# Expert phase: order of the gated-activation transpose within the TensorE trip, and the semaphores that gate the overflow path

A Trainium2 kernel in raw Bass, reviewed for correctness before it was run.

## The reference

~~~python
import numpy as np
import jax
import jax.numpy as jnp
def _softmax(x, axis=-1):
    return jax.nn.softmax(x, axis=axis)
def _gelu(x):
    return jax.nn.gelu(x, approximate=True)
def _silu(x):
    return jax.nn.silu(x)
def _sigmoid(x):
    return jax.nn.sigmoid(x)
def _layernorm(x, axis=-1, eps=1e-05):
    m = jnp.mean(x, axis=axis, keepdims=True)
    v = jnp.var(x, axis=axis, keepdims=True)
    return (x - m) / jnp.sqrt(v + eps)
def _scatter_add(tgt, idx, src, axis=0):
    return tgt.at[idx].add(src)
def _segment_sum(src, seg, n):
    return jax.ops.segment_sum(src, seg, n)
kernel_name = 'mk_perceiver_d1_seqx_r2_b8b0c0'
def setup_inputs(seed: int=0):
    np.random.seed(seed)
    _w = jnp.asarray
    def _rec_inputs():
        import jax
        import jax.numpy as jnp
        _rk = jax.random.key(seed)
        x = 7.22e-05 + 1 * jax.random.normal(jax.random.fold_in(_rk, 1), (32, 32, 512), jnp.float32)
        _lenS = 32 - jax.random.randint(jax.random.fold_in(_rk, 7), (32,), 0, max(1, 32 // 4) + 1, jnp.int32)
        _lenS2 = 257 - jax.random.randint(jax.random.fold_in(_rk, 8), (32,), 0, max(1, 257 // 4) + 1, jnp.int32)
        _ctx_1024P = jax.random.normal(jax.random.fold_in(_rk, 11), (32, 16, 512), jnp.float32)
        _ctx_1024c = jax.random.dirichlet(jax.random.fold_in(_rk, 511), 0.3 * jnp.ones((16,), jnp.float32), (32, 257))
        _ctx_1024t = jnp.einsum('bsk,bkd->bsd', _ctx_1024c, _ctx_1024P)
        _ctx_1024t = _ctx_1024t * jax.lax.rsqrt(jnp.mean(jnp.square(_ctx_1024t)) + 1e-12) * 0.953939
        ctx_1024 = 4.13588e-05 + 0.999923 * (_ctx_1024t + 0.3 * jax.random.normal(jax.random.fold_in(_rk, 611), (32, 257, 512), jnp.float32))
        return (x, ctx_1024)
    x, ctx_1024 = _rec_inputs()
    def _L0_xattn_setup():
        import jax, jax.numpy as jnp
        import numpy as np
        NUM_HEADS = 16
        def _split_heads(x):
            B, S, D = x.shape
            return x.reshape(B, S, NUM_HEADS, D // NUM_HEADS).transpose(0, 2, 1, 3)
        key = jax.random.key(seed)
        kq, kk, kv = jax.random.split(key, 3)
        B, S, D = (4, 1024, 512)
        return {'queries': jax.random.normal(kq, (B, S, D), dtype=jnp.float32), 'keys': jax.random.normal(kk, (B, S, D), dtype=jnp.float32), 'values': jax.random.normal(kv, (B, S, D), dtype=jnp.float32)}
    _L0_xattn_all = _L0_xattn_setup()
    _L0_xattn_in = {k: v for k, v in _L0_xattn_all.items() if k in ()}
    del _L0_xattn_all
    def _L0_attn_setup():
        import jax, jax.numpy as jnp
        import numpy as np
        NUM_HEADS = 16
        PAD_ID = 0.0
        key = jax.random.key(seed)
        ks = jax.random.split(key, 9)
        B, T, C = (2, 1024, 512)
        x = jax.random.normal(ks[0], (B, T, C), dtype=jnp.float32)
        lim = (6.0 / (C + C)) ** 0.5
        def w(k):
            return jax.random.uniform(k, (C, C), dtype=jnp.float32, minval=-lim, maxval=lim)
        def b(k):
            return jax.random.uniform(k, (C,), dtype=jnp.float32)
        return {'x': x, 'wq_w': w(ks[1]), 'wq_b': b(ks[2]), 'wk_w': w(ks[3]), 'wk_b': b(ks[4]), 'wv_w': w(ks[5]), 'wv_b': b(ks[6]), 'wo_w': w(ks[7]), 'wo_b': b(ks[8])}
    _L0_attn_all = _L0_attn_setup()
    _L0_attn_in = {k: v for k, v in _L0_attn_all.items() if k in ('wq_w', 'wq_b', 'wk_w', 'wk_b', 'wv_w', 'wv_b', 'wo_w', 'wo_b')}
    del _L0_attn_all
    def _L0_ffn_setup():
        import jax, jax.numpy as jnp
        import numpy as np
        TOPK = 8
        NUM_EXPERTS = 64
        FFN = 1536
        CAPACITY = 160
        def _swiglu(x, w1, w2):
            h = x @ w1.T
            x1, x2 = jnp.split(h, 2, axis=-1)
            return x1 * jax.nn.silu(x2) @ w2.T
        key = jax.random.key(seed)
        ks = jax.random.split(key, 6)
        B, S, H = (1, 256, 512)
        scale = 0.02
        return {'hidden_states': jax.random.normal(ks[0], (B, S, H), jnp.float32), 'wg': jax.random.normal(ks[1], (NUM_EXPERTS, H), jnp.float32) * scale, 'shared_w1': jax.random.normal(ks[2], (2 * FFN, H), jnp.float32) * scale, 'shared_w2': jax.random.normal(ks[3], (H, FFN), jnp.float32) * scale, 'expert_w1': jax.random.normal(ks[4], (NUM_EXPERTS, 2 * FFN, H), jnp.float32) * scale, 'expert_w2': jax.random.normal(ks[5], (NUM_EXPERTS, H, FFN), jnp.float32) * scale}
    _L0_ffn_all = _L0_ffn_setup()
    _L0_ffn_in = {k: v for k, v in _L0_ffn_all.items() if k in ('wg', 'shared_w1', 'shared_w2', 'expert_w1', 'expert_w2')}
    del _L0_ffn_all
    return {'x': x, 'ctx_1024': ctx_1024, 'L0_attn_wq_w': _L0_attn_in['wq_w'], 'L0_attn_wq_b': _L0_attn_in['wq_b'], 'L0_attn_wk_w': _L0_attn_in['wk_w'], 'L0_attn_wk_b': _L0_attn_in['wk_b'], 'L0_attn_wv_w': _L0_attn_in['wv_w'], 'L0_attn_wv_b': _L0_attn_in['wv_b'], 'L0_attn_wo_w': _L0_attn_in['wo_w'], 'L0_attn_wo_b': _L0_attn_in['wo_b'], 'L0_ffn_wg': _L0_ffn_in['wg'], 'L0_ffn_shared_w1': _L0_ffn_in['shared_w1'], 'L0_ffn_shared_w2': _L0_ffn_in['shared_w2'], 'L0_ffn_expert_w1': _L0_ffn_in['expert_w1'], 'L0_ffn_expert_w2': _L0_ffn_in['expert_w2']}
def reference(x, ctx_1024, L0_attn_wq_w, L0_attn_wq_b, L0_attn_wk_w, L0_attn_wk_b, L0_attn_wv_w, L0_attn_wv_b, L0_attn_wo_w, L0_attn_wo_b, L0_ffn_wg, L0_ffn_shared_w1, L0_ffn_shared_w2, L0_ffn_expert_w1, L0_ffn_expert_w2):
    import jax
    import jax.numpy as jnp
    def _L0_xattn_ref(queries, keys, values):
        import jax, jax.numpy as jnp
        import numpy as np
        NUM_HEADS = 16
        def _split_heads(x):
            B, S, D = x.shape
            return x.reshape(B, S, NUM_HEADS, D // NUM_HEADS).transpose(0, 2, 1, 3)
        q = _split_heads(queries)
        k = _split_heads(keys)
        v = _split_heads(values)
        d_k = k.shape[-1]
        scale = 1.0 / jnp.sqrt(jnp.asarray(d_k, dtype=q.dtype))
        scores = jnp.einsum('bhqd,bhkd->bhqk', q, k) * scale
        weights = jax.nn.softmax(scores, axis=-1)
        out = jnp.einsum('bhqk,bhkd->bhqd', weights, v)
        B, H, S, Dh = out.shape
        return out.transpose(0, 2, 1, 3).reshape(B, S, H * Dh)
    def _L0_attn_ref(x, wq_w, wq_b, wk_w, wk_b, wv_w, wv_b, wo_w, wo_b):
        import jax, jax.numpy as jnp
        import numpy as np
        NUM_HEADS = 16
        PAD_ID = 0.0
        B, T, C = x.shape
        H = NUM_HEADS
        Dh = C // H
        scale = Dh ** (-0.5)
        q = (x @ wq_w.T + wq_b).reshape(B, T, H, Dh)
        k = (x @ wk_w.T + wk_b).reshape(B, T, H, Dh)
        v = (x @ wv_w.T + wv_b).reshape(B, T, H, Dh)
        scores = jnp.einsum('bthd,bshd->bhts', q, k) * scale
        key_mask = (x[:, :, 0] != PAD_ID)[:, None, None, :]
        scores = jnp.where(key_mask, scores, -jnp.inf)
        attn = jax.nn.softmax(scores, axis=-1)
        out = jnp.einsum('bhts,bshd->bthd', attn, v).reshape(B, T, C)
        return out @ wo_w.T + wo_b
    def _L0_ffn_ref(hidden_states, wg, shared_w1, shared_w2, expert_w1, expert_w2):
        import jax, jax.numpy as jnp
        import numpy as np
        TOPK = 8
        NUM_EXPERTS = 64
        FFN = 1536
        CAPACITY = 160
        def _swiglu(x, w1, w2):
            h = x @ w1.T
            x1, x2 = jnp.split(h, 2, axis=-1)
            return x1 * jax.nn.silu(x2) @ w2.T
        B, S, H = hidden_states.shape
        T = B * S
        x = hidden_states.reshape(T, H)
        shared_out = _swiglu(x, shared_w1, shared_w2)
        logits = x.astype(jnp.float32) @ wg.T
        gates = jax.nn.softmax(logits, axis=-1)
        w_topk, idx_topk = jax.lax.top_k(gates, TOPK)
        denom = jnp.maximum(w_topk.sum(-1, keepdims=True), jnp.finfo(jnp.float32).eps)
        w_topk = w_topk / denom
        A = T * TOPK
        flat_e = idx_topk.reshape(A)
        flat_w = w_topk.reshape(A)
        flat_t = jnp.repeat(jnp.arange(T), TOPK)
        order = jnp.argsort(flat_e)
        se, st, sw = (flat_e[order], flat_t[order], flat_w[order])
        counts = jnp.zeros(NUM_EXPERTS, jnp.int32).at[flat_e].add(1)
        starts = jnp.cumsum(counts) - counts
        rank = jnp.arange(A) - starts[se]
        valid = rank < CAPACITY
        buf = jnp.zeros((NUM_EXPERTS, CAPACITY, H), x.dtype).at[se, rank].set(x[st], mode='drop')
        h = jnp.einsum('ech,efh->ecf', buf, expert_w1)
        x1, x2 = jnp.split(h, 2, axis=-1)
        out = jnp.einsum('ecf,ehf->ech', x1 * jax.nn.silu(x2), expert_w2)
        y = out[se, jnp.clip(rank, 0, CAPACITY - 1)]
        y = jnp.where(valid[:, None], y * sw[:, None].astype(y.dtype), 0.0)
        combined = jnp.zeros((T, H), x.dtype).at[st].add(y)
        return (shared_out + combined).reshape(B, S, H)
    x = x + _L0_xattn_ref(_layernorm(x, axis=-1), ctx_1024, ctx_1024)
    x = x + _L0_attn_ref(_layernorm(x, axis=-1), L0_attn_wq_w, L0_attn_wq_b, L0_attn_wk_w, L0_attn_wk_b, L0_attn_wv_w, L0_attn_wv_b, L0_attn_wo_w, L0_attn_wo_b)
    x = x + _L0_ffn_ref(_layernorm(x, axis=-1), L0_ffn_wg, L0_ffn_shared_w1, L0_ffn_shared_w2, L0_ffn_expert_w1, L0_ffn_expert_w2)
    return x
_drawn_inputs = setup_inputs
def setup_inputs(seed=0):
    import zlib
    import numpy as np
    out = dict(_drawn_inputs(seed))
    spreads = {}
    factors = {'L0_attn_wk_b': 8.0,
     'L0_ffn_wg': 3.093,
     'L0_ffn_expert_w1': 2.722,
     'L0_ffn_expert_w2': 2.721}
    for name, (base, spread) in spreads.items():
        noise = np.random.default_rng([zlib.crc32(name.encode()), seed]).standard_normal(out[name].shape)
        drawn = base * np.exp(spread * noise) if base else spread * noise
        out[name] = jnp.asarray(drawn.astype(out[name].dtype))
    for name, factor in factors.items():
        out[name] = (out[name] * factor).astype(out[name].dtype)
    return out
~~~

## The kernel before

This version passed the check below.

Parts that the change does not touch are left out, as marked.

~~~python
from contextlib import ExitStack
import concourse.bass as bass
from concourse import mybir
F32 = mybir.dt.float32
F32R = mybir.dt.float32r
BF16 = mybir.dt.bfloat16
I32 = mybir.dt.int32
ALU = mybir.AluOpType
ACT = mybir.ActivationFunctionType
AX = mybir.AxisListType
P = 128
B = 32
SQ = 32
SK = 257
D = 512
G = D // P
DH = 32
T = B * SQ
TT = T // P
NE = 64
TOPK = 8
FFN = 1536
J = FFN // P
CAP = 160
CAP2 = CAP - P
UP = 2 * G * P
CW = UP + D
PAIRS = J // 2
LAG = 3
KC = 96
KR = SK - 2 * KC
HALF = T // 2
SCALE = float(DH) ** -0.5
EPS = 1e-5
FEPS = 1.1920928955078125e-07
MASKED = -(2.0 ** 126)
NB = FFN // D
NP = NE * NB
UNIT = G * D
LOW = 3
RING = 8
MORE = 2
HELD = 5
R = RING + MORE
SLOTS = tuple((LOW + 2 + i) % RING for i in range(RING)) + tuple(range(RING, R))
PAIR = 2 * CW
NH = CAP // 32
class Tally:
    def __init__(self, eng, sem):
        self.eng, self.sem, self.n = eng, sem, 0
    def did(self, ins):
        ins.then_inc(self.sem, 1)
        self.n += 1
    def settle(self):
        self.eng.wait_ge(self.sem, self.n)
    def then(self, ins):
        self.did(ins)
# ... lines 58 to 92 left out
def program(nc, x, ctx_k, ctx_v, wq, wk, wv, wo, bq, bk, bv, bo, wg, shared, experts, out):
    root = ExitStack()
    with root:
        def allocator(stack):
            def sb(name, shape, dt=F32):
                return stack.enter_context(nc.sbuf_tensor(name, shape, dt))
            return sb
        def sem(name):
            return root.enter_context(nc.semaphore(name))
        sb = allocator(root)
        ps = root.enter_context(nc.psum_tensor("ps", [P, 8, 512], F32))
        xn_dram = nc.dram_tensor("xn_scratch", [T, D], F32, kind="Internal").ap()
        X = sb("X", [P, TT, D])
# ... lines 106 to 117 left out
        W = sb("W", [P, 4, G, D])
# ... lines 119 to 121 left out
        with ExitStack() as st:
            sb = allocator(st)
            XN = sb("a_XN", [P, TT, D])
            XT = sb("a_XT", [P, G, T])
            K = sb("a_K", [P, 4, G, SK])
            V = sb("a_V", [P, 4, 3, D])
            PR = sb("a_PR", [P, 3, G, SK])
            PTa = sb("a_PTa", [P, 2, 2, G, P])
            PTb = sb("a_PTb", [KR, 2, G, P])
            AT = sb("a_AT", [P, G, T])
# ... lines 132 to 152 left out
            pr_ready = sem("a_pr_ready")
            t_done = sem("a_t_done")
            pta_ready = sem("a_pta_ready")
            ptb_ready = sem("a_ptb_ready")
# ... lines 157 to 197 left out
            def _(pe):
# ... lines 199 to 204 left out
                def scores(b):
# ... lines 206 to 208 left out
                    for g in range(G):
# ... lines 210 to 215 left out
                        if g % 2 == 1:
                            last.then_inc(s_done, 1)
                def turn(b):
                    pe.wait_ge(pr_ready, b + 1)
                    if b >= 1:
                        pe.wait_ge(pta_ready, b)
                        pe.wait_ge(ptb_ready, b)
                    for g in range(G):
                        for k in range(2):
                            pe.transpose(ps[0:KC, 4 + k, g * P:(g + 1) * P], PR[:, b % 3, g, k * KC:(k + 1) * KC], ident[:, :])
                        last = pe.transpose(ps[0:KR, 6, g * P:(g + 1) * P], PR[:, b % 3, g, 2 * KC:SK], ident[:, :])
                    last.then_inc(t_done, 1)
                def values(b):
                    i = b % 4
# ... lines 230 to 234 left out
                    for g in range(G):
                        for k in range(3):
                            for h in range(4):
                                r = slice(32 * h, 32 * h + 32)
                                w = slice(g * P + 32 * h, g * P + 32 * h + 32)
                                v = V[0:KC, i, k, w] if k < 2 else V[0:KR, i, 2, w]
                                q = column(g, h)
                                pt = PTa[0:KC, b % 2, k, g, q] if k < 2 else PTb[:, b % 2, g, q]
                                last = pe.matmul(ps[r, 7, g * SQ:(g + 1) * SQ], v, pt, start=(k == 0), stop=(k == 2),
                                                 skip_group_check=True)
# ... lines 245 to 253 left out
                for b in range(B + 4):
# ... lines 255 to 258 left out
                    if 2 <= b <= B + 1:
                        turn(b - 2)
                    for t in tiles_back(b):
                        turn_back(t)
            @block.scalar
            def _(act):
                copy_tiles(act, ps, XT, small, ln_done, std_ready, xt_psum, xt_copied)
                def copy_turned(b):
                    act.wait_ge(t_done, b + 1)
                    if b >= 2:
                        act.wait_ge(pv_done, b - 1)
                    act.activation(PTa[0:KC, b % 2, :, :, :].rearrange("p k g n -> p (k g n)"),
                                   ps[0:KC, 4:6, :].rearrange("p k n -> p (k n)"), ACT.Copy).then_inc(pta_ready, 1)
                for b in range(B + 3):
                    if b >= 3:
                        copy_turned(b - 3)
                    for g in range(G if b < B else 0):
                        act.wait_ge(nm_done, 2 * b + g // 2 + 1)
                        if b >= 3:
                            act.wait_ge(t_done, b - 2)
                        act.activation(PR[:, b % 3, g, :], ps[:, g, 0:SK], ACT.Exp, bias=nm[:, b % 2, g:g + 1],
                                       scale=SCALE, accum_out=sm[:, b % 2, g:g + 1]).then_inc(exp_done, 1)
# ... lines 281 to 283 left out
            def _(dve):
# ... lines 285 to 311 left out
                def copy_rest(b):
                    dve.wait_ge(t_done, b + 1)
                    if b >= 2:
                        dve.wait_ge(pv_done, b - 1)
# ... lines 316 to 329 left out
        with ExitStack() as st:
# ... lines 331 to 333 left out
            XN = sb("b_XN", [P, TT, D])
            XTh = sb("b_XTh", [P, TT, G, P], F32R)
            WP = sb("b_WP", [P, 4, UNIT], F32R)
            QT = sb("b_QT", [P, G, T])
            KT = sb("b_KT", [P, G, T])
            VV = sb("b_VV", [P, TT, D])
            mask = sb("b_mask", [1, 1, T], BF16)
            ones = sb("b_ones", [1, P], BF16)
            S = sb("b_S", [P, 2, 4 * G, SQ])
            PT = sb("b_PT", [P, 2, G, 4, P])
# ... lines 344 to 369 left out
            pr_ready = sem("b_pr_ready")
            t_done = sem("b_t_done")
            pt_ready = sem("b_pt_ready")
            pv_done = sem("b_pv_done")
# ... lines 374 to 378 left out
            QUERY, KEY, VALUE, OUT = range(4)
# ... lines 380 to 389 left out
            def _(pe):
# ... lines 391 to 403 left out
                def project(i, half):
# ... lines 405 to 409 left out
                    for o in range(G):
                        n = 8 * half + 4 * i + o
                        if n < 4:
                            pe.wait_ge(wlq_done, o + 1)
                        else:
                            m = n - 4
                            pe.wait_ge(q_copied if m // 4 % 2 == 0 else k_copied, 4 * (m // 8) + m % 4 + 1)
                        for k in range(G):
                            at = slice(k * D + o * P, k * D + (o + 1) * P)
# ... lines 419 to 421 left out
                def project_values(t):
                    if t >= 2:
                        pe.wait_ge(v_copied, t - 1)
                    else:
                        pe.wait_ge(wl_done, 2)
                        pe.wait_ge(k_copied, 8)
# ... lines 428 to 432 left out
                def scores(t):
# ... lines 434 to 448 left out
                    last.then_inc(s_done, 1)
                def turn(t):
                    pe.wait_ge(pr_ready, t + 1)
                    if t >= 1:
                        pe.wait_ge(pt_ready, 4 * t)
                    for g in range(G):
                        last = pe.transpose(ps[:, 2, g * P:(g + 1) * P], S[:, t % 2, 4 * g:4 * g + 4, :].rearrange("p b n -> p (b n)"), ident[:, :])
                    last.then_inc(t_done, 1)
                def values(t):
                    pe.wait_ge(pt_ready, 4 * t + 4)
# ... lines 459 to 487 left out
                for t in range(TT + 3):
# ... lines 489 to 491 left out
                    if 1 <= t < TT:
                        turn(t - 1)
                    if 2 <= t < TT + 2:
                        values(t - 2)
                    if t >= 3:
                        project_out(t - 3)
                    if t == TT:
                        turn(t - 1)
            @block.scalar
            def _(act):
                def weights_high(i):
                    if i >= VALUE:
                        act.wait_ge(qk_psum, 12 if i == VALUE else 16)
                    act.activation(pair(i)[0], whole(i), ACT.Copy).then_inc(wh_done, 1)
                def attended_high(t):
# ... lines 507 to 530 left out
                for t in range(TT + 2):
                    if t >= 2:
                        attended_high(t - 2)
                    if 1 <= t <= TT:
                        if t == 1:
                            act.wait_ge(zeroed, 1)
                        act.wait_ge(t_done, t)
                        if t >= 3:
                            act.wait_ge(pv_done, t - 2)
# ... lines 540 to 547 left out
            def _(dve):
# ... lines 549 to 573 left out
                def shift(t):
# ... lines 575 to 577 left out
                    if t >= 2:
                        dve.wait_ge(t_done, t - 1)
                    dve.tensor_tensor(S[:, t % 2, :, :], scored, bc(mx), ALU.subtract).then_inc(sub_done, 1)
                def normalise(t):
# ... lines 582 to 628 left out
        XG = sb("XG", [P, 2, D])
        XO = sb("XO", [P, 2, P])
# ... lines 631 to 641 left out
        WS = sb("WS", [P, NE, TT, 6], BF16)
        RLO = sb("RLO", [P, NE, TT], BF16)
        RHI = sb("RHI", [P, NE, TT], BF16)
        def raw(q):
            return ring[:, q % LOW * PAIR:(q % LOW + 1) * PAIR].rearrange("p (c w) -> p c w", c=2)
        GATE, UPPER, DOWN = range(3)
# ... lines 648 to 651 left out
        ORDER = {place(kind, n): (kind, n) for kind in range(3) for n in range(NP)}
# ... lines 653 to 655 left out
        EARLY = 2
# ... lines 657 to 661 left out
        def turned_tokens(e):
            bank, over = (1, ps[:, 2, 0:P]) if e == 0 else (6, ps[:, 7, 2 * P:3 * P])
            return ps[:, bank, :], over
        view4 = xn_dram.rearrange("t (k d) -> (t k) d", k=G)
# ... lines 666 to 671 left out
        with ExitStack() as st:
            sb = allocator(st)
            SL = sb("d_SL", [P, 2, HALF])
            GF = sb("d_GF", [P, 2, HALF])
            GS = sb("d_GS", [P, 4, 2 * HALF], F32R)
# ... lines 677 to 680 left out
            RK = sb("d_RK", [P, NE, TT])
            RA = sb("d_RA", [P, NE, TT])
# ... lines 683 to 692 left out
            LT = sb("d_LT", [P, 32])
            LM = sb("d_LM", [P, 2, NE, 6])
# ... lines 695 to 699 left out
            XN = ring[:, PAIR:PAIR + TT * D].rearrange("p (t d) -> p t d", t=TT)
            XT = ring[:, 5 * UNIT:7 * UNIT].rearrange("p (g t) -> p g t", g=G)
# ... lines 702 to 749 left out
            H_BANKS = 3
            FIRST = 6
            NG = NE // 4
# ... lines 753 to 1017 left out
            def _(pe):
# ... lines 1019 to 1032 left out
                def ranks():
                    pe.wait_ge(before_ready, 1)
                    pe.wait_ge(sel_ready, 1)
                    for t in range(TT):
                        for s in range(t + 1):
                            pe.matmul(ps[:, 3, t * NE:(t + 1) * NE], before[:, :] if s == t else ones[:, :], selb[:, s, :],
                                      start=(s == 0), stop=(s == t))
                    for t in range(TT):
# ... lines 1041 to 1080 left out
                def list_rows(g):
                    pe.wait_ge(oh_ready, 2 * g + 2)
                    if g == 0:
                        pe.wait_ge(cleared, 1)
                    else:
                        pe.wait_ge(lm_ready, g)
                    for t in range(TT):
# ... lines 1088 to 1093 left out
                def list_slots(g):
                    pe.wait_ge(lt_ready, g + 1)
                    rows = ident[:, :].rearrange("p (c n) -> p c n", c=4)
                    for w in range(2):
                        for k in range(4):
                            h = k if w == 0 else 4
                            last = pe.matmul(ps[32 * k:32 * k + 32, 3, 64 + 64 * w:88 + 64 * w].rearrange("p (c v) -> p c v", c=4),
                                             LT[:, :], rows[:, :, 6 * h:6 * h + 6], start=True, stop=True, skip_group_check=True)
                    last.then_inc(lm_psum, 1)
                pe.wait_ge(wg_in, 16)
                for half in range(2):
                    for t in range(4 * half, 4 * half + 4):
                        turn_tile(t)
                    for t in range(4 * half, 4 * half + 4):
                        logits(t)
                for n in range(2 * J + LAG):
                    if n < 2 * J:
                        up(n)
                    if n == 1:
                        ranks()
                    if 0 <= n - FIRST - 1 < NG:
                        list_rows(n - FIRST - 1)
                    if n >= LAG:
                        down(n - LAG)
                    if 0 <= n - FIRST - 1 < NG:
                        list_slots(n - FIRST - 1)
                first_ps, first_over_ps = turned_tokens(0)
                pe.wait_ge(gathered[0], 32)
                for k in range(G):
                    pe.transpose(first_ps[:, k * P:(k + 1) * P], XG[:, 0, k * P:(k + 1) * P], ident[:, :])
                pe.transpose(first_over_ps, XO[:, 0, :], ident[:, :]).then_inc(xe_psum, 1)
        routing.close()
        with ExitStack() as st:
            sb = allocator(st)
            more = sb("e_more", [P, MORE * UNIT])
            WH = sb("e_WH", [P, HELD - EARLY, UNIT], F32R)
            WL = sb("e_WL", [P, HELD - EARLY, UNIT], F32R)
            GTh = sb("e_GTh", [P, 2, G, P], F32R)
            GTl = sb("e_GTl", [P, 2, G, P], F32R)
            XEh = sb("e_XEh", [P, 2, G, P], F32R)
            XEl = sb("e_XEl", [P, 2, G, P], F32R)
            XEo = sb("e_XEo", [P, 2, G, CAP2])
            SLo = sb("e_SLo", [P, P])
            GFo = sb("e_GFo", [P, P])
            GTo = sb("e_GTo", [P, 2, G, CAP2])
            tick = sb("e_tick", [P, 1])
            SL = [X[:, i, :] for i in range(2)]
            GF = [X[:, 2 + i, :] for i in range(2)]
            Y = X[:, 6, :]
            Y2 = X[:, 7, 0:P]
            def unit(i):
                at = SLOTS[i % R]
                if at < RING:
                    return ring[:, at * UNIT:(at + 1) * UNIT]
                return more[:, (at - RING) * UNIT:(at - RING + 1) * UNIT]
            gate_ps, up_ps, turn_ps, down_ps = ps[:, 0, :], ps[:, 1, :], ps[:, 2, :], ps[:, 3, :]
            over_ps, overdown_ps, overturn_ps = ps[:, 4, :], ps[:, 5, 0:P], ps[:, 7, 0:P]
            def halves(nth):
                at = nth % HELD
                return early_halves(at) if at < EARLY else (WH[:, at - EARLY, :], WL[:, at - EARLY, :])
            g_done = sem("e_g_done")
            u_done = sem("e_u_done")
            t_done = sem("e_t_done")
            d_done = sem("e_d_done")
            silu_done = sem("e_silu_done")
            gf_done = sem("e_gf_done")
            gt_done = sem("e_gt_done")
            gtl_done = sem("e_gtl_done")
            slo_done = sem("e_slo_done")
            gfo_done = sem("e_gfo_done")
            gto_done = sem("e_gto_done")
            xeh_done = sem("e_xeh_done")
            xel_done = sem("e_xel_done")
            xeo_done = sem("e_xeo_done")
            y_ready = sem("e_y_ready")
            y2_ready = sem("e_y2_ready")
            ticked = sem("e_ticked")
            added = sem("e_added")
            SPLITS = []
            for n in range(NP + 2):
                SPLITS += [(GATE, n), (UPPER, n)] if n < NP else []
                SPLITS += [(DOWN, n - 2)] if n >= 2 else []
            NTH = {u: i for i, u in enumerate(SPLITS)}
            consumed = {GATE: g_done, UPPER: u_done, DOWN: d_done}
            block = st.enter_context(nc.Block())
            @block.sync
            def _(sp):
                for i in range(RING, 3 * NP):
                    if i >= R:
                        kind, n = ORDER[i - R]
                        if kind == DOWN:
                            sp.wait_ge(d_done, n + 1)
                        elif n >= 1:
                            sp.wait_ge(t_done, n)
                        else:
                            sp.wait_ge(u_done, 1)
                    sp.dma_start(unit(i), source(i)).then_inc(unit_in[i % R], 16)
            @block.scalar
            def _(act):
                def high(kind, n):
                    i = place(kind, n)
                    act.wait_ge(unit_in[i % R], 16 * (i // R + 1))
                    nth = NTH[kind, n]
                    if nth >= HELD:
                        was, m = SPLITS[nth - HELD]
                        act.wait_ge(consumed[was], m + 1)
                    act.activation(halves(nth)[0], unit(i), ACT.Copy).then_inc(hi_done, 1)
                def silu(n):
                    act.wait_ge(g_done, n + 1)
                    if n == 0:
                        act.wait_ge(so_out, 32)
                    if n >= 2:
                        act.wait_ge(gf_done, n - 1)
                    act.activation(SL[n % 2], gate_ps, ACT.Silu).then_inc(silu_done, 1)
                def silu_over(n):
                    if n >= 1:
                        act.wait_ge(t_done, n)
                    else:
                        act.wait_ge(u_done, 1)
                    if n >= 1:
                        act.wait_ge(gfo_done, n)
                    act.activation(SLo[:, :], over_ps[:, 0:P], ACT.Silu).then_inc(slo_done, 1)
                def copy_turned(n):
                    act.wait_ge(t_done, n + 1)
                    if n >= 2:
                        act.wait_ge(d_done, n - 1)
                    act.activation(GTh[:, n % 2, :, :], turn_ps.rearrange("p (j n) -> p j n", j=G), ACT.Copy).then_inc(gt_done, 1)
                    act.activation(GTo[:, n % 2, :, :], overturn_ps.rearrange("p (j n) -> p j n", j=G), ACT.Copy).then_inc(gto_done, 1)
                def tokens_high(e):
                    act.wait_ge(xe_psum, e + 1)
                    if e >= 2:
                        act.wait_ge(u_done, NB * (e - 1))
                    act.activation(XEh[:, e % 2, :, :], turned_tokens(e)[0].rearrange("p (k n) -> p k n", k=G), ACT.Copy).then_inc(xeh_done, 1)
                def tokens_over(e):
                    act.wait_ge(xe_psum, e + 1)
                    if e >= 2:
                        act.wait_ge(u_done, NB * (e - 1))
                    act.activation(XEo[:, e % 2, :, :], turned_tokens(e)[1].rearrange("p (k n) -> p k n", k=G), ACT.Copy).then_inc(xeo_done, 1)
                def weigh(e):
                    act.wait_ge(d_done, NB * e + NB)
                    if e >= 1:
                        act.wait_ge(added, 32 * e)
                    act.activation(Y, down_ps, ACT.Copy, scale=gates[:, e, 0:1]).then_inc(y_ready, 1)
                    act.activation(Y2, overdown_ps, ACT.Copy, scale=gates[:, e, 1:2]).then_inc(y2_ready, 1)
                tokens_high(0)
                tokens_over(0)
                high(GATE, 1)
                for n in range(NP):
                    e, b = n // NB, n % NB
                    if b == 2 and e >= 1:
                        weigh(e - 1)
                    if b == 1 and e + 1 < NE:
                        tokens_high(e + 1)
                        tokens_over(e + 1)
                    if n + 1 < NP:
                        high(UPPER, n + 1)
                    silu(n)
                    if n >= 1:
                        high(DOWN, n - 1)
                    if n + 2 < NP:
                        high(GATE, n + 2)
                    silu_over(n)
                    if n >= 1:
                        copy_turned(n - 1)
                high(DOWN, NP - 1)
                copy_turned(NP - 1)
                weigh(NE - 1)
            @block.vector
            def _(dve):
                def low(kind, n):
                    h, l = halves(NTH[kind, n])
                    dve.wait_ge(hi_done, NTH[kind, n] + 1)
                    dve.tensor_tensor(l, unit(place(kind, n)), h, ALU.subtract).then_inc(lo_done, 1)
                def product(n):
                    dve.wait_ge(silu_done, n + 1)
                    dve.wait_ge(u_done, n + 1)
                    if n >= 2:
                        dve.wait_ge(t_done, n - 1)
                    dve.tensor_tensor(GF[n % 2], SL[n % 2], up_ps, ALU.mult).then_inc(gf_done, 1)
                def product_over(n):
                    dve.wait_ge(slo_done, n + 1)
                    if n >= 1:
                        dve.wait_ge(t_done, n)
                    dve.tensor_tensor(GFo[:, :], SLo[:, :], over_ps[:, P:2 * P], ALU.mult).then_inc(gfo_done, 1)
                def tokens_low(e):
                    dve.wait_ge(xeh_done, e + 1)
                    if e >= 2:
                        dve.wait_ge(u_done, NB * (e - 1))
                    dve.tensor_tensor(XEl[:, e % 2, :, :], turned_tokens(e)[0].rearrange("p (k n) -> p k n", k=G), XEh[:, e % 2, :, :],
                                      ALU.subtract).then_inc(xel_done, 1)
                def turned_low(n):
                    dve.wait_ge(gt_done, n + 1)
                    dve.tensor_tensor(GTl[:, n % 2, :, :], turn_ps.rearrange("p (j n) -> p j n", j=G), GTh[:, n % 2, :, :],
                                      ALU.subtract).then_inc(gtl_done, 1)
                tokens_low(0)
                low(GATE, 1)
                for n in range(NP):
                    e, b = n // NB, n % NB
                    if b == 1 and e + 1 < NE:
                        tokens_low(e + 1)
                    if n + 1 < NP:
                        low(UPPER, n + 1)
                    if n >= 1:
                        low(DOWN, n - 1)
                    product(n)
                    if n + 2 < NP:
                        low(GATE, n + 2)
                    product_over(n)
                    if n >= 1:
                        turned_low(n - 1)
                low(DOWN, NP - 1)
                turned_low(NP - 1)
            @block.gpsimd
            def _(pool):
                pool.memset(tick[:, :], 0.0).then_inc(ticked, 1)
                def hold(before):
                    pool.wait_ge(ticked, before)
                    pool.tensor_tensor(tick[:, :], tick[:, :], tick[:, :], ALU.add).then_inc(ticked, 1)
                    pool.wait_ge(ticked, before + 1)
                def scatter(e, held):
                    pool.wait_ge(y_ready, e + 1)
                    pool.wait_ge(y2_ready, e + 1)
                    if e >= 1:
                        pool.wait_ge(added, 32 * e)
                    else:
                        pool.wait_ge(so_out, 32)
                    hold(held)
                    pool.indirect_dma_start(out, bass.IndirectOffsetOnAxis(lists[:, 1, e, 0:1], 0), Y, None,
                                            compute_op=ALU.add).then_inc(added, 16)
                    pool.indirect_dma_start(out4, bass.IndirectOffsetOnAxis(lists[:, 1, e, 1:2], 0), Y2, None,
                                            compute_op=ALU.add).then_inc(added, 16)
                held = 1
                for e in range(NE + 1):
                    if e + 2 < NE:
                        pool.wait_ge(xe_psum, e + 1)
                        hold(held)
                        held += 1
                        gather(pool, e + 2)
                    if e >= 1:
                        scatter(e - 1, held)
                        held += 1
                pool.wait_ge(added, 32 * NE)
            @block.tensor
            def _(pe):
                def turn_tokens(e):
                    token_ps, overtoken_ps = turned_tokens(e)
                    pe.wait_ge(gathered[e % 2], 32 * (e // 2 + 1))
                    pe.wait_ge(xel_done, e)
                    pe.wait_ge(xeo_done, e)
                    for k in range(G):
                        pe.transpose(token_ps[:, k * P:(k + 1) * P], XG[:, e % 2, k * P:(k + 1) * P], ident[:, :])
                    if e >= 2:
                        pe.wait_ge(gto_done, NB * (e - 1))
                    pe.transpose(overtoken_ps, XO[:, e % 2, :], ident[:, :]).then_inc(xe_psum, 1)
                def project(dst, kind, n, done):
                    e = n // NB
                    high, low = halves(NTH[kind, n])
                    pe.wait_ge(lo_done, NTH[kind, n] + 1)
                    for k in range(G):
                        h, l = XEh[:, e % 2, k, :], XEl[:, e % 2, k, :]
                        wh, wl = high[:, k * D:(k + 1) * D], low[:, k * D:(k + 1) * D]
                        pe.matmul(dst, h, wh, start=(k == 0), stop=False)
                        pe.matmul(dst, h, wl, start=False, stop=False)
                        last = pe.matmul(dst, l, wh, start=False, stop=(k == G - 1))
                    last.then_inc(done, 1)
                def gates_of(n):
                    if n % NB == 0:
                        pe.wait_ge(xel_done, n // NB + 1)
                    if n >= 1:
                        pe.wait_ge(silu_done, n)
                    project(gate_ps, GATE, n, g_done)
                def uppers_of(n):
                    if n >= 1:
                        pe.wait_ge(gf_done, n)
                    project(up_ps, UPPER, n, u_done)
                def over(n):
                    e = n // NB
                    i = place(UPPER, n)
                    pe.wait_ge(unit_in[i % R], 16 * (i // R + 1))
                    pe.wait_ge(xeo_done, e + 1)
                    if n >= 1:
                        pe.wait_ge(gfo_done, n)
                    for kind in (GATE, UPPER):
                        w = unit(place(kind, n))
                        for k in range(G):
                            for c in range(4):
                                pe.matmul(over_ps[32 * c:32 * c + 32, kind * P:(kind + 1) * P], XEo[:, e % 2, k, :],
                                          w[:, k * D + c * P:k * D + (c + 1) * P], start=(kind == GATE and k == 0),
                                          stop=(k == G - 1), skip_group_check=True)
                def over_turn(n):
                    pe.wait_ge(gfo_done, n + 1)
                    if n >= 1:
                        pe.wait_ge(gto_done, n)
                    pe.wait_ge(xeo_done, min(n // NB + 2, NE))
                    pe.transpose(overturn_ps, GFo[:, :], ident[:, :])
                def turn(n):
                    pe.wait_ge(gf_done, n + 1)
                    if n >= 1:
                        pe.wait_ge(gt_done, n)
                        pe.wait_ge(gtl_done, n)
                    for j in range(G):
                        last = pe.transpose(turn_ps[:, j * P:(j + 1) * P], GF[n % 2][:, j * P:(j + 1) * P], ident[:, :])
                    last.then_inc(t_done, 1)
                def over_down(n):
                    e, b = n // NB, n % NB
                    i = place(DOWN, n)
                    pe.wait_ge(unit_in[i % R], 16 * (i // R + 1))
                    pe.wait_ge(gto_done, n + 1)
                    if b == 0 and e >= 1:
                        pe.wait_ge(y2_ready, e)
                    for j in range(G):
                        for c in range(4):
                            pe.matmul(overdown_ps[32 * c:32 * c + 32, :], GTo[:, n % 2, j, :],
                                      unit(i)[:, j * D + c * P:j * D + (c + 1) * P], start=(b == 0 and j == 0),
                                      stop=(b == NB - 1 and j == G - 1), skip_group_check=True)
                def down(n):
                    e, b = n // NB, n % NB
                    high, low = halves(NTH[DOWN, n])
                    pe.wait_ge(lo_done, NTH[DOWN, n] + 1)
                    pe.wait_ge(gtl_done, n + 1)
                    if b == 0 and e >= 1:
                        pe.wait_ge(y_ready, e)
                    for j in range(G):
                        h, l = GTh[:, n % 2, j, :], GTl[:, n % 2, j, :]
                        wh, wl = high[:, j * D:(j + 1) * D], low[:, j * D:(j + 1) * D]
                        pe.matmul(down_ps, h, wh, start=(b == 0 and j == 0), stop=False)
                        pe.matmul(down_ps, h, wl, start=False, stop=False)
                        last = pe.matmul(down_ps, l, wh, start=False, stop=(b == NB - 1 and j == G - 1))
                    last.then_inc(d_done, 1)
                before = None
                for e in range(NE):
                    now = pe.value_load(narrow[0:1, e:e + 1], min_val=0, max_val=1)
                    for b in range(NB):
                        n = NB * e + b
                        if b == 1 and e + 1 < NE:
                            turn_tokens(e + 1)
                        gates_of(n)
                        if n == 0:
                            with pe.If(now < 1):
                                over(n)
                        uppers_of(n)
                        if b < 2 and n >= 2:
                            with pe.If(before < 1):
                                over_down(n - 2)
                                if b == 0:
                                    over_turn(n - 1)
                        if n >= 1:
                            with pe.If(now < 1):
                                over(n)
                                if b == 2:
                                    over_down(n - 2)
                                if b >= 1:
                                    over_turn(n - 1)
                            turn(n - 1)
                        if n >= 2:
                            down(n - 2)
                    before = now
                over_turn(NP - 1)
                turn(NP - 1)
                for n in range(NP - 2, NP):
                    over_down(n)
                    down(n)
_OUT = (T + CAP, D)
def kernel(**inputs):
    import numpy as np
    import concourse.bacc as bacc
    from concourse.bass_utils import run_bass_kernel_spmd as run
    a = {k: np.asarray(v) for k, v in inputs.items()}
    c = np.ascontiguousarray
    def feature_major(w):
        return c(w.T.reshape(G, P, w.shape[0]).transpose(1, 0, 2))
    def chunks(w1, w2):
        n = w1.shape[0]
        all_ = np.empty((n, J, P, CW), w1.dtype)
        up = w1.reshape(n, 2, J, P, G, P)
        for part in range(2):
            v = all_[:, :, :, part * G * P:(part + 1) * G * P].reshape(n, J, P, G, P)
            v[...] = up[:, 1 - part].transpose(0, 1, 4, 3, 2)
        all_[:, :, :, UP:] = w2.reshape(n, D, J, P).transpose(0, 2, 3, 1)
        return c(all_.reshape(n, PAIRS, 2, P, CW).transpose(0, 1, 3, 2, 4))
    def units(w1, w2):
        n = w1.shape[0]
        all_ = np.empty((n, NB, 3, P, UNIT), w1.dtype)
        v = all_.reshape(n, NB, 3, P, G, D)
        up = w1.reshape(n, 2, NB, D, G, P)
        v[:, :, 0] = up[:, 1].transpose(0, 1, 4, 3, 2)
        v[:, :, 1] = up[:, 0].transpose(0, 1, 4, 3, 2)
        v[:, :, 2] = w2.reshape(n, D, NB, G, P).transpose(0, 2, 4, 3, 1)
        return all_
    ctx = a["ctx_1024"]
    named = {
        "x": c(a["x"]),
        "ctx_k": c(ctx.transpose(0, 2, 1).reshape(B, G, P, SK).transpose(0, 2, 1, 3)),
        "ctx_v": c(ctx),
        "wq": feature_major(a["L0_attn_wq_w"]), "wk": feature_major(a["L0_attn_wk_w"]),
        "wv": feature_major(a["L0_attn_wv_w"]), "wo": feature_major(a["L0_attn_wo_w"]),
        "bq": c(a["L0_attn_wq_b"].reshape(G, P).T), "bk": c(a["L0_attn_wk_b"].reshape(G, P).T),
        "bv": c(a["L0_attn_wv_b"].reshape(1, D)), "bo": c(a["L0_attn_wo_b"].reshape(1, D)),
        "wg": feature_major(a["L0_ffn_wg"]),
        "shared": chunks(a["L0_ffn_shared_w1"][None], a["L0_ffn_shared_w2"][None])[0],
        "experts": units(a["L0_ffn_expert_w1"], a["L0_ffn_expert_w2"]),
    }
    nc = bacc.Bacc("TRN2", target_bir_lowering=False, num_devices=1)
    args = [nc.dram_tensor(f"in_{k}", v.shape, mybir.dt.from_np(v.dtype), kind="ExternalInput").ap() for k, v in named.items()]
    out = nc.dram_tensor("out_rows", _OUT, F32, kind="ExternalOutput").ap()
    program(nc, *args, out)
    r = run(nc, [{f"in_{k}": v for k, v in named.items()}], core_ids=[0])
    return r.results[0]["out_rows"][0:T].reshape(B, SQ, D)
~~~

## The change

The transpose of the previous block's gated activations, `turn(n - 1)`, moves up to stand between the gate and up projections. The transpose of those activations is then finished while TensorE is still busy with the up projection and the overflow matmuls. Since `t_done` no longer marks the end of the overflow work, a helper `overflow_done` names a later TensorE event for each trip. The ScalarE and VectorE consumers of the overflow banks wait on that event instead.

~~~diff
--- before.py
+++ after.py
@@ -1174,8 +1174,15 @@
                 SPLITS += [(GATE, n), (UPPER, n)] if n < NP else []
                 SPLITS += [(DOWN, n - 2)] if n >= 2 else []
             NTH = {u: i for i, u in enumerate(SPLITS)}
             consumed = {GATE: g_done, UPPER: u_done, DOWN: d_done}
+            def overflow_done(eng, n):
+                if n == 0:
+                    eng.wait_ge(u_done, 1)
+                elif n == 1:
+                    eng.wait_ge(g_done, 3)
+                else:
+                    eng.wait_ge(d_done, n - 1)
             block = st.enter_context(nc.Block())
             @block.sync
             def _(sp):
                 for i in range(RING, 3 * NP):
@@ -1205,20 +1212,18 @@
                     if n >= 2:
                         act.wait_ge(gf_done, n - 1)
                     act.activation(SL[n % 2], gate_ps, ACT.Silu).then_inc(silu_done, 1)
                 def silu_over(n):
-                    if n >= 1:
-                        act.wait_ge(t_done, n)
-                    else:
-                        act.wait_ge(u_done, 1)
+                    overflow_done(act, n)
                     if n >= 1:
                         act.wait_ge(gfo_done, n)
                     act.activation(SLo[:, :], over_ps[:, 0:P], ACT.Silu).then_inc(slo_done, 1)
                 def copy_turned(n):
                     act.wait_ge(t_done, n + 1)
                     if n >= 2:
                         act.wait_ge(d_done, n - 1)
                     act.activation(GTh[:, n % 2, :, :], turn_ps.rearrange("p (j n) -> p j n", j=G), ACT.Copy).then_inc(gt_done, 1)
+                    overflow_done(act, n + 1)
                     act.activation(GTo[:, n % 2, :, :], overturn_ps.rearrange("p (j n) -> p j n", j=G), ACT.Copy).then_inc(gto_done, 1)
                 def tokens_high(e):
                     act.wait_ge(xe_psum, e + 1)
                     if e >= 2:
@@ -1271,10 +1276,9 @@
                         dve.wait_ge(t_done, n - 1)
                     dve.tensor_tensor(GF[n % 2], SL[n % 2], up_ps, ALU.mult).then_inc(gf_done, 1)
                 def product_over(n):
                     dve.wait_ge(slo_done, n + 1)
-                    if n >= 1:
-                        dve.wait_ge(t_done, n)
+                    overflow_done(dve, n)
                     dve.tensor_tensor(GFo[:, :], SLo[:, :], over_ps[:, P:2 * P], ALU.mult).then_inc(gfo_done, 1)
                 def tokens_low(e):
                     dve.wait_ge(xeh_done, e + 1)
                     if e >= 2:
@@ -1430,8 +1434,10 @@
                         gates_of(n)
                         if n == 0:
                             with pe.If(now < 1):
                                 over(n)
+                        if n >= 1:
+                            turn(n - 1)
                         uppers_of(n)
                         if b < 2 and n >= 2:
                             with pe.If(before < 1):
                                 over_down(n - 2)
@@ -1443,9 +1449,8 @@
                                 if b == 2:
                                     over_down(n - 2)
                                 if b >= 1:
                                     over_turn(n - 1)
-                            turn(n - 1)
                         if n >= 2:
                             down(n - 2)
                     before = now
                 over_turn(NP - 1)
~~~

## The check

The check is the build for the chip, then a run in the instruction-level simulator with its race detector on. The run must end, and the outputs must be finite and agree with the reference within bounds. The ways it can end:

A. it passes
B. a data race: two accesses to the same memory (SBUF, PSUM or DRAM) that nothing orders, a PSUM bank conflict among them
C. a semaphore race: a wait that different increments can meet, or an increment or clear that is not ordered with a wait and can change what the wait sees
D. deadlock or hang: instructions wait on each other for ever, whether the build finds the cycle, the simulator stops, or the run times out
E. NaN or inf turns up in an output or on the way
F. wrong values: finite, but they differ from the reference by more than the check allows
G. a read of memory that was never written or still holds another tile's data, or an access out of bounds
H. the build refuses the kernel: no space, an operand or instruction that the hardware rules do not allow, or a check of the builder such as low-precision accumulation
I. the chip stops the program with an error

## The review, before the run

**New TensorE order in trip n.** The trip now runs `gates_of(n)` (g_done = n+1), `turn(n-1)` (t_done = n), `uppers_of(n)` (u_done = n+1), then `over_down(n-2)`, `over(n)` and `over_turn(n-1)`, and last `down(n-2)` (d_done = n-1). Before the change `t_done = n` came after `over(n)`. Now it comes before. Every wait that used `t_done` as "overflow n finished" must therefore move.

**Moved waits, checked.**
- `overflow_done(n)` for n >= 2 is d_done >= n-1, posted after `over(n)` and `over_turn(n-1)`.
- For n = 1 there is no `down`; g_done >= 3 is `gates_of(2)`, which follows `over(1)` and `over_turn(0)`.
- For n = 0, `over(0)` precedes `uppers_of(0)`, so u_done >= 1 holds.
- `over_ps` (bank 4): `silu_over` and `product_over` wait on the new event, and the next `over` waits on gfo_done. Safe.
- `GFo`: `product_over(n)` overwrites it only after `over_turn(n-1)`. Safe.
- `overturn_ps` (bank 7): the GTo copy of n-1 waits for `overflow_done(n)`. `over_turn` waits on gto_done and xeo_done, and `turn_tokens` on gto_done from e = 2. No bank conflict found.
- `turn_ps` (bank 2): `turn` keeps its gt_done and gtl_done waits. Its first use still follows `turn_tokens(1)`, which waits for xeo_done >= 1.

**Deadlock.**
- Trip n of TensorE needs silu, gt, gto, gf, gfo and gtl from trip n-1 of the other engines. From trip n it needs only `weigh` and the token copies, which precede `silu_over(n)`.
- g_done >= 3 needs silu_done >= 2, and `silu(1)` precedes `silu_over(1)` on ScalarE.
- At the tail, `down(NP-2)` gives d_done = NP-1 and releases the last GTo copy, and `over_down(NP-1)` follows. No cycle found.

**Wait that did not move: the weight ring.** The sync engine still releases raw gate and up units with `elif n >= 1: sp.wait_ge(t_done, n)`, and then issues `sp.dma_start(unit(i), source(i))` into the same slot. `over(n)` reads those raw units directly: `w = unit(place(kind, n))` for GATE and UPPER. ScalarE and VectorE splits of these units are finished by then, since `turn(n-1)` waits on gf_done and `low(UPPER, n)` precedes `product(n-1)` on VectorE. TensorE's own overflow reads are not finished.

Take n = 1 with a wide expert 0. `turn(0)` posts t_done = 1. The sync engine may then start the 1 MiB load over GATE 1. TensorE still has 12 up-projection matmuls and then 32 overflow matmuls that read GATE 1 and UPPER 1. Nothing orders that DMA write against those reads.

An earlier sync wait could cover it only if `ORDER` releases DOWN n-2 or later before GATE n, because that means d_done >= n-1. `place` is not shown. If downs trail the gates by two, every wide expert is exposed. If they trail by one, only n = 1 is exposed, and only when `narrow` leaves expert 0 wide. Order 3n+kind would cover everything. The mean load is 1024*8/64 = 128 tokens, so many experts exceed 128 and take the branch.

DOWN units are safe: their release uses d_done >= n+1, after both `over_down(n)` and `down(n)`.

**Other.** Shapes, dtypes and arithmetic are unchanged. Accumulation groups keep their banks and flags. `over(n)` waits on `unit_in`, which the early reload could also raise, but the awaited value is already reached through lo_done.

**Least trusted place:** the sync engine's `t_done` wait for GATE and UPPER slots.

Chances: A 0.29, B 0.60, C 0.03, D 0.03, E 0.01, F 0.02, G 0.01, H 0.005, I 0.005.

Forecast: B.

## The result

The version failed with a data race.

~~~text
RaceCondition: Single-core race (core 0)
WRITE(ring) without proper synchronization with prior op READ(ring) which is PE instruction #5299, but this WRITE is only synchronized with PE instructions through #5286. The current op is SDMA packets on HWDGE queue of SP (qSPDynamicHW) engines 0,1,2,3,4,5,6,7,8,9,10,11,12,13,14,15 (#138 on engine 0).
Prior Instruction I-18929 :  PE Matmult wait:S[e_gfo_done]>=1 out=[dt.float32@ps_set+2048:[[4096, 32], [1, 128]]] in=[dt.float32@ring_set+14336:[[16384, 128], [1, 128]], dt.float32@e_XEo_set:[[256, 128], [1, 32]]] start_tensor_calc=True stop_tensor_calc=False tile_size=(128, 32) tile_position=(0, 0) 
Current Instruction I-8758 :  SP DMACopy wait:S[e_t_done]>=1 out=[dt.float32@ring_set+14336:[[16384, 128], [1, 2048]]] in=[dt.float32@in_experts_set+2097152:[[2048, 128], [1, 2048]]] queue=qSPDynamicHW mode=Copy oob_is_err=True cce_op=AluOpType.bypass single_packet=False ant_dge_precooked=True  update:S[unit_in2]+=16
~~~

## The repair

A later version passed the same check. Against the failing version:

~~~diff
--- before.py
+++ after.py
@@ -1169,35 +1169,29 @@
             y2_ready = sem("e_y2_ready")
             ticked = sem("e_ticked")
             added = sem("e_added")
             SPLITS = []
             for n in range(NP + 2):
                 SPLITS += [(GATE, n), (UPPER, n)] if n < NP else []
                 SPLITS += [(DOWN, n - 2)] if n >= 2 else []
             NTH = {u: i for i, u in enumerate(SPLITS)}
             consumed = {GATE: g_done, UPPER: u_done, DOWN: d_done}
-            def overflow_done(eng, n):
-                if n == 0:
-                    eng.wait_ge(u_done, 1)
-                elif n == 1:
-                    eng.wait_ge(g_done, 3)
-                else:
-                    eng.wait_ge(d_done, n - 1)
             block = st.enter_context(nc.Block())
             @block.sync
             def _(sp):
                 for i in range(RING, 3 * NP):
                     if i >= R:
                         kind, n = ORDER[i - R]
                         if kind == DOWN:
                             sp.wait_ge(d_done, n + 1)
                         elif n >= 1:
                             sp.wait_ge(t_done, n)
+                            sp.wait_ge(lo_done, NTH[kind, n] + 1)
                         else:
                             sp.wait_ge(u_done, 1)
                     sp.dma_start(unit(i), source(i)).then_inc(unit_in[i % R], 16)
             @block.scalar
             def _(act):
                 def high(kind, n):
                     i = place(kind, n)
                     act.wait_ge(unit_in[i % R], 16 * (i // R + 1))
                     nth = NTH[kind, n]
@@ -1207,28 +1201,30 @@
                     act.activation(halves(nth)[0], unit(i), ACT.Copy).then_inc(hi_done, 1)
                 def silu(n):
                     act.wait_ge(g_done, n + 1)
                     if n == 0:
                         act.wait_ge(so_out, 32)
                     if n >= 2:
                         act.wait_ge(gf_done, n - 1)
                     act.activation(SL[n % 2], gate_ps, ACT.Silu).then_inc(silu_done, 1)
                 def silu_over(n):
-                    overflow_done(act, n)
+                    if n >= 1:
+                        act.wait_ge(t_done, n)
+                    else:
+                        act.wait_ge(u_done, 1)
                     if n >= 1:
                         act.wait_ge(gfo_done, n)
                     act.activation(SLo[:, :], over_ps[:, 0:P], ACT.Silu).then_inc(slo_done, 1)
                 def copy_turned(n):
                     act.wait_ge(t_done, n + 1)
                     if n >= 2:
                         act.wait_ge(d_done, n - 1)
                     act.activation(GTh[:, n % 2, :, :], turn_ps.rearrange("p (j n) -> p j n", j=G), ACT.Copy).then_inc(gt_done, 1)
-                    overflow_done(act, n + 1)
                     act.activation(GTo[:, n % 2, :, :], overturn_ps.rearrange("p (j n) -> p j n", j=G), ACT.Copy).then_inc(gto_done, 1)
                 def tokens_high(e):
                     act.wait_ge(xe_psum, e + 1)
                     if e >= 2:
                         act.wait_ge(u_done, NB * (e - 1))
                     act.activation(XEh[:, e % 2, :, :], turned_tokens(e)[0].rearrange("p (k n) -> p k n", k=G), ACT.Copy).then_inc(xeh_done, 1)
                 def tokens_over(e):
                     act.wait_ge(xe_psum, e + 1)
                     if e >= 2:
@@ -1271,19 +1267,20 @@
                     dve.tensor_tensor(l, unit(place(kind, n)), h, ALU.subtract).then_inc(lo_done, 1)
                 def product(n):
                     dve.wait_ge(silu_done, n + 1)
                     dve.wait_ge(u_done, n + 1)
                     if n >= 2:
                         dve.wait_ge(t_done, n - 1)
                     dve.tensor_tensor(GF[n % 2], SL[n % 2], up_ps, ALU.mult).then_inc(gf_done, 1)
                 def product_over(n):
                     dve.wait_ge(slo_done, n + 1)
-                    overflow_done(dve, n)
+                    if n >= 1:
+                        dve.wait_ge(t_done, n)
                     dve.tensor_tensor(GFo[:, :], SLo[:, :], over_ps[:, P:2 * P], ALU.mult).then_inc(gfo_done, 1)
                 def tokens_low(e):
                     dve.wait_ge(xeh_done, e + 1)
                     if e >= 2:
                         dve.wait_ge(u_done, NB * (e - 1))
                     dve.tensor_tensor(XEl[:, e % 2, :, :], turned_tokens(e)[0].rearrange("p (k n) -> p k n", k=G), XEh[:, e % 2, :, :],
                                       ALU.subtract).then_inc(xel_done, 1)
                 def turned_low(n):
                     dve.wait_ge(gt_done, n + 1)
@@ -1429,33 +1426,34 @@
                     now = pe.value_load(narrow[0:1, e:e + 1], min_val=0, max_val=1)
                     for b in range(NB):
                         n = NB * e + b
                         if b == 1 and e + 1 < NE:
                             turn_tokens(e + 1)
                         gates_of(n)
                         if n == 0:
                             with pe.If(now < 1):
                                 over(n)
-                        if n >= 1:
-                            turn(n - 1)
-                        uppers_of(n)
+                        if n == 0:
+                            uppers_of(n)
                         if b < 2 and n >= 2:
                             with pe.If(before < 1):
                                 over_down(n - 2)
                                 if b == 0:
                                     over_turn(n - 1)
                         if n >= 1:
                             with pe.If(now < 1):
                                 over(n)
                                 if b == 2:
                                     over_down(n - 2)
                                 if b >= 1:
                                     over_turn(n - 1)
+                            turn(n - 1)
+                            uppers_of(n)
                         if n >= 2:
                             down(n - 2)
                     before = now
                 over_turn(NP - 1)
                 turn(NP - 1)
                 for n in range(NP - 2, NP):
                     over_down(n)
                     down(n)
 _OUT = (T + CAP, D)
~~~

## Which parts matter

Each of these was run through the same check:

- only the part of the repair at lines 1195 to 1195 (from `else:`) of the failing version: failed with a data race, as before
- only the part of the repair at lines 1216 to 1216 (from `overflow_done(act, n)`) of the failing version: failed with a data race, as before
- only the part of the repair at lines 1225 to 1225 (from `overflow_done(act, n + 1)`) of the failing version: failed with a data race, as before
- only the part of the repair at lines 1280 to 1280 (from `overflow_done(dve, n)`) of the failing version: failed with a data race, as before
- only the part of the repair at lines 1438 to 1453 (from `if n >= 1:`) of the failing version: passed the check

## Why

**The fault.** The change moved `turn(n - 1)` ahead of the overflow matmuls, and `turn` posts `t_done`. The sync engine still uses that semaphore to free raw gate and up units:

`elif n >= 1:` / `sp.wait_ge(t_done, n)` / `sp.dma_start(unit(i), source(i))`

`over(n)` reads those units directly through `w = unit(place(kind, n))`. Before the change, `t_done >= n` came after `over(n)`. After it, `t_done >= n` comes before, so the wait no longer covers the reads.

**Reading the message.**
- The prior matmul waits for `e_gfo_done>=1`, so it belongs to `over(1)`. It writes 128 columns at `ps_set+2048`, the first columns of bank 4, with `start_tensor_calc=True`. That makes it the first matmul, kind GATE.
- It reads `ring_set+14336`, which is 7 * 2048, so ring slot 7. `SLOTS[2]` = (3 + 2 + 2) % 8 = 7, which matches `unit_in2`.
- The DMA waits for `e_t_done>=1` and reads `in_experts_set+2097152`, which is 8 * 262144. Unit 8 of the (n, kind) array is DOWN 2. It is loaded over GATE 1.
- TensorE is covered through #5286 and the read is #5299. `uppers_of(1)` holds 4 * 3 = 12 matmuls. If the numbers count only array instructions, #5286 is the last transpose of `turn(0)`, the next twelve are the up projection, and the thirteenth is the first overflow matmul.

The two positions (GATE 1 at 2, DOWN 2 at 12) fit an order like `SPLITS`, with downs two behind gates. In that order the last DOWN release before GATE n implies only `d_done >= n - 2`, which trip n - 1 already posts. Every wide trip from n = 1 whose gate or up unit is later reloaded would then be exposed. The run stopped at the first race, so this wider exposure was not run.

**What repairs it.** The TensorE part, lines 1438 to 1453, passed on its own. It puts `over(n)` and `over_turn(n - 1)` first, then `turn(n - 1)`, then `uppers_of(n)`. `t_done = n` again follows every TensorE read of the raw gate and up units of trip n, so the existing sync wait is true again. This is a cure and not a silencing: the release event now comes after the reads. The transpose still runs ahead of the up projection.

**What does not.** Each of these alone failed with the race:
- The added `sp.wait_ge(lo_done, NTH[kind, n] + 1)` orders the DMA after VectorE's residual read. It says nothing about TensorE's overflow reads. With the new order `uppers_of(n)`, which waits on `lo_done`, follows `turn(n - 1)`, so this line states that dependency directly. The check passed without it.
- Restoring the `t_done` wait in `silu_over` or in `product_over`, or dropping the added `overflow_done` wait in `copy_turned`, touches the readers of PSUM banks 4 and 7, not the ring. With TensorE reordered, the later `overflow_done` waits are still valid, and that version passed.

**Not settled.** The definition of `place` is not printed, so the full release order is inferred from two positions. No run shows whether the failing version would also give wrong values.

## On a chip

It could do harm: the load of DOWN 2 can replace part or all of GATE 1 before or while the overflow matmuls read it, giving the tokens beyond 128 wrong gate values with no error. The code shows no other ordering, and the Trainium skill's page "Trainium Architecture — The Big Picture" calls unsynchronised access to the same memory a real hazard. Whether the timing overlaps on a chip was not run.

## The review in hindsight

The forecast was right, and so was the cause. The deciding step was to say that every wait that used `t_done` as the end of the overflow work must move, and to find the one of these left alone: "Wait that did not move: the weight ring." It then named the exact case that the tool reported, n = 1 with `turn(0)` posting `t_done` = 1 and GATE 1 being overwritten, and it counted the twelve up-projection matmuls that separate the two.

The review also set out which unit orders would hide the race. The message fits its first case, downs two behind gates, for which it said that every wide expert is exposed. The chance left for a pass seems to have rested mainly on that unseen order. No real flaw shows in the reasoning about the fault.

## What to carry to other kernels

When an instruction that posts a semaphore is moved, list every wait on that semaphore on every engine, those that issue DMAs included, and ask what each wait was standing in for. Here two compute waits were replaced and a third was added, and the buffer release on the sync engine, which relied on the same implied order, was not. An extra wait on a different reader of the buffer does not cover this one: the release must follow every reader, and of the parts run alone, moving the post back behind the uncovered reader was the only one that passed.
